# A change to a kernel

A Trainium2 kernel in raw Bass. Each change is traced through the code before it is run; then its result is given, and at the end why.

## The inputs

From the reference program:

~~~python
kernel_name = 'mk_conv_preact_d2_conv_nchw32_r4_d6d470'
~~~

The reference program's inputs, by name, type and shape:

~~~text
x: float32 [8, 32, 64, 64]
L0_conv_W_ih_f: float32 [64, 32]
L0_conv_W_hh_f: float32 [64, 16]
L0_conv_b_ih_f: float32 [64]
L0_conv_b_hh_f: float32 [64]
L0_conv_W_ih_b: float32 [64, 32]
L0_conv_W_hh_b: float32 [64, 16]
L0_conv_b_ih_b: float32 [64]
L0_conv_b_hh_b: float32 [64]
L0_conv_W_lin: float32 [32, 32]
L0_conv_b_lin: float32 [32]
L1_conv_conv_w: float32 [32, 32, 3, 3]
L1_conv_conv_b: float32 [32]
L1_conv_offx_dw_w: float32 [32, 1, 3, 3]
L1_conv_offx_dw_b: float32 [32]
L1_conv_offx_bn_g: float32 [32]
L1_conv_offx_bn_b: float32 [32]
L1_conv_offx_pw_w: float32 [9, 32, 1, 1]
L1_conv_offx_pw_b: float32 [9]
L1_conv_offy_dw_w: float32 [32, 1, 3, 3]
L1_conv_offy_dw_b: float32 [32]
L1_conv_offy_bn_g: float32 [32]
L1_conv_offy_bn_b: float32 [32]
L1_conv_offy_pw_w: float32 [9, 32, 1, 1]
L1_conv_offy_pw_b: float32 [9]
L1_conv_dscx_w: float32 [32, 32, 9]
L1_conv_dscy_w: float32 [32, 32, 9]
L1_conv_fus_w: float32 [32, 96, 1, 1]
L1_conv_fus_bn_g: float32 [32]
L1_conv_fus_bn_b: float32 [32]
~~~

## The kernel

This version passes the check below. Parts that the changes do not touch are left out, as marked.

~~~python
import concourse.bass as bass
from concourse import mybir
from contextlib import ExitStack
F32 = mybir.dt.float32
BF16 = mybir.dt.bfloat16
P = 128
Q = 4
C = 32
S = 64
PIX = S * S
L = 2 * PIX
HID = 16
K = 9
SEQ = 2 * S
DQ = Q * HID
GROUP = 4
NG = S // GROUP
ROWS = 8
CH = ROWS * S
NCH = L // CH
PAD = S + 2
PARTS = 3
NOFF = Q * K
ONE_ROW = PARTS * NOFF
NROW = ONE_ROW + 2
HROWS = ROWS // 2
SL = HROWS * S
NSEL = Q * 4 + 2
GN_EPS = 1e-5
BN_EPS = 1e-5
GN1, GN2, BNX, BNY, BNF = range(5)
(V_BLIN, V_CONVB, V_FG, V_FB, V_G1, V_G2) = range(6)
V_DWB, V_BNG, V_BNB, V_PWB = 6, 8, 10, 12
V_DW = 14
NVEC = V_DW + 18
def build(nc, x, wx, whh, wlin, gate_bias, gate_ind, cw, fus, dsc, pw, dm, vec, avg, sel, pos, out):
    ACT = mybir.ActivationFunctionType
    ALU = mybir.AluOpType
    AX = mybir.AxisListType
    ds = bass.ds
    ctx = ExitStack()
    with ctx:
        def sb(name, shape, dt=F32):
            return ctx.enter_context(nc.sbuf_tensor(name, shape, dt))
        def sem(name):
            return ctx.enter_context(nc.semaphore(name))
        xs = sb("xs", [P, L])
        img = sb("img", [P, 2 * PAD * PAD])
# ... lines 49 to 52 left out
        vecs = sb("vecs", [P, NVEC])
# ... lines 54 to 63 left out
        psum = ctx.enter_context(nc.psum_tensor("psum", [P, 8 * CH], F32))
        ps = [psum[:, i * CH:(i + 1) * CH] for i in range(8)]
# ... lines 66 to 72 left out
        def region(n):
            nonlocal o
            o += n
            return wide[:, o - n:o]
# ... lines 77 to 94 left out
        h_x = wide[:, 0:L]
        h_y = wide[:, L:2 * L]
        hxv = h_x.rearrange("p (b h w) -> p b h w", b=2, h=S)
        hyv = h_y.rearrange("p (b h w) -> p b h w", b=2, h=S)
        hv = (hxv, hyv)
        o = 0
        wm = region(2 * Q * K * C).rearrange("p (a q n) -> p a q n", a=2, q=Q)
        xc = region(2 * SL).rearrange("p (a n) -> p a n", a=2)
        vt = region(2 * 4 * Q * SL).rearrange("p (a k q n) -> p a k q n", a=2, k=4, q=Q)
        v8 = region(2 * 2 * SL).rearrange("p (a q n) -> p a q n", a=2, q=2)
        yt = region(2 * Q * HROWS * P).rearrange("p (a q r m) -> p a q r m", a=2, q=Q, r=HROWS)
        assert o <= 2 * L
        fin = h_y
        of = offs[:, :].bitcast(F32)
        stats_y = of[:, 0:2 * NCH * 6].rearrange("p (n s) -> p n s", s=6)
        cw_s = of[:, 0:K * P].rearrange("p (k m) -> p k m", k=K)
        cwf = of[:, K * P:2 * K * P].rearrange("p (k m) -> p k m", k=K)
        fus_s = of[:, 2 * K * P:2 * K * P + P]
        dmask = seq[0:ONE_ROW + 1, L:L + NROW].bitcast(BF16).rearrange("p (a n) -> p a n", a=2)
        ob = [offs[:, a * L:(a + 1) * L] for a in range(2)]
        x_in = [sem(f"x_in{b}") for b in range(2)]; lstm_in = sem("lstm_in"); conv_in = sem("conv_in"); misc_in = sem("misc_in")
        pos_in = sem("pos_in"); dmask_in = sem("dmask_in"); act_turn = sem("act_turn"); stored = sem("stored")
        mean_in = sem("mean_in"); mean_out = sem("mean_out"); dev_in = sem("dev_in")
        var_out = sem("var_out"); sqrt_in = sem("sqrt_in"); sqrt_out = sem("sqrt_out")
        norm_done = sem("norm_done"); link = sem("link")
        xg_ready = sem("xg_ready"); gb_ready = sem("gb_ready")
        gates_ready = [sem(f"gates_ready{b}") for b in range(2)]
        sig_ready = [sem(f"sig_ready{b}") for b in range(2)]
        prod_ready = [sem(f"prod_ready{b}") for b in range(2)]
        c_ready = [sem(f"c_ready{b}") for b in range(2)]
        tc_ready = [sem(f"tc_ready{b}") for b in range(2)]
        h_ready = [sem(f"h_ready{b}") for b in range(2)]
        xst_ready = sem("xst_ready"); x_used = sem("x_used"); h_stored = sem("h_stored"); hf_stored = sem("hf_stored"); pool_turn = sem("pool_turn"); h_last = sem("h_last")
        pe_turn = sem("pe_turn")
        lin_ready = sem("lin_ready"); x1_ready = sem("x1_ready")
        fuse_mm = sem("fuse_mm"); zeroed = sem("zeroed"); fuse_ev = sem("fuse_ev"); pool_chain = sem("pool_chain")
        pad_zero = sem("pad_zero"); pad_ready = [sem(f"pad_ready{b}") for b in range(2)]
        conv_mm = sem("conv_mm"); conv_ev = sem("conv_ev")
        dw_done = sem("dw_done"); relu_done = sem("relu_done")
        off_mm = sem("off_mm"); part1 = sem("part1"); rest1 = sem("rest1")
        part2 = sem("part2"); rest2 = sem("rest2"); part3 = sem("part3")
        relu_v = sem("relu_v"); part1_v = sem("part1_v"); part2_v = sem("part2_v"); part3_v = sem("part3_v")
        rows_set = sem("rows_set")
        wm_zero = sem("wm_zero"); wm_ready = sem("wm_ready"); y8_zero = sem("y8_zero")
        xc_ready = sem("xc_ready"); d_ready = sem("d_ready"); d_read = sem("d_read"); v_ready = sem("v_ready")
        y_ready = sem("y_ready"); y_read = sem("y_read"); y8_ready = sem("y8_ready"); y8_read = sem("y8_read")
        out_ready = sem("out_ready"); out_read = sem("out_read"); fin_relu = sem("fin_relu"); fin_ready = sem("fin_ready")
        def pad_rows(b, row, dy, dx, n):
            return pad[:, b, ds(row + dy, n), dx:dx + S]
        def stream_gates(b, j):
            c0 = (4 * (j // GROUP) + 2 * b) * CH
            return psum[:, c0:c0 + 2 * CH].rearrange("p (g f t) -> p g f t", g=4, f=GROUP)[:, :, j % GROUP]
        UNROLL = 2 * GROUP
        ACT_UNROLL = 2 * UNROLL
        HATS = 9
        def hat_tile(par, i):
            return v8[:, par, :, :] if i == 8 else vt[:, par, i // 2, 2 * (i % 2):2 * (i % 2) + 2, :]
        HAT_STEP = (0, 1, 3, 4, 6, 7, 9, 10, 12)
        D_BANK, Y_BANK, Y8_BANK, O_BANK = (0, 1, 2), (3, 4), 5, (6, 7)
        ND = 3
        NORM_BANK = 7
        CONV_SPLIT = 1
        block = ctx.enter_context(nc.Block())
        @block.sync
        def _(sp):
# ... lines 160 to 164 left out
            sp.dma_start(wlin_s, wlin).then_inc(lstm_in, 16)
            sp.wait_ge(lin_ready, NCH)
            sp.dma_start(dmask, dm.bitcast(BF16)).then_inc(dmask_in, 16)
            sp.wait_ge(conv_ev, 2 + NCH)
            for a in range(2):
                sp.dma_start(ob[a][ONE_ROW + 1:ONE_ROW + 2, :], pos.bitcast(BF16)).then_inc(pos_in, 16)
# ... lines 171 to 177 left out
            sp.wait_ge(stored, 16 * 8 * Q)
        @block.gpsimd
        def _(pool):
            chain = [0]
            def step(ins):
                chain[0] += 1
                ins.then_inc(pool_chain, 1)
                pool.wait_ge(pool_chain, chain[0])
            nc.gpsimd.memset(y8[:, :, :, :, :], 0.0).then_inc(y8_zero, 1)
            nc.gpsimd.memset(gc, 0.0)
            nc.gpsimd.memset(hst, 0.0).then_inc(zeroed, 1)
            nc.gpsimd.nop().then_inc(h_stored, 2)
            def stage_x(rows, rows_b, par):
                nc.gpsimd.tensor_copy(xst[:, par, 0].rearrange("p f (b t) -> p f b t", b=2),
                                      xg[:, :, rows, :].rearrange("p b f t -> p f b t"))
                nc.gpsimd.tensor_copy(xst[:, par, 1, ::-1].rearrange("p f (b t) -> p f b t", b=2),
                                      xg[:, :, rows_b, :].rearrange("p b f t -> p f b t")).then_inc(xst_ready, 1)
            def store_h(rows, rows_b, par, count, stores, staged):
                for b in range(2):
                    pool.wait_ge(h_ready[b], count)
                pool.wait_ge(xst_ready, staged)
                pool.sem_inc(pool_turn, 1)
                tile = hst[:, par * GROUP:(par + 1) * GROUP]
                nc.gpsimd.tensor_copy(hall[0:DQ, rows].rearrange("p f b t -> p f (b t)"), tile[0:DQ]).then_inc(hf_stored, 1)
                pool.wait_ge(hf_stored, stores)
                pool.sem_inc(pool_turn, 1)
                nc.gpsimd.tensor_copy(hall[DQ:P, rows_b].rearrange("p f b t -> p f (b t)"), tile[DQ:P, ::-1]
                                      ).then_inc(h_stored, 1)
            pool.wait_ge(xst_ready, 1)
            stage_x(ds(GROUP, GROUP), ds(S - 2 * GROUP, GROUP), 1)
            with pool.Fori(0, NG // 2 - 1) as it:
                for par in range(2):
                    pool.wait_ge(x_used, it * 2 + (par + 1))
                    pool.wait_ge(h_stored, it * 2 + (par + 2))
                    pool.sem_inc(pool_turn, 1)
                    stage_x(ds(it * (2 * GROUP) + (par + 2) * GROUP, GROUP),
                            ds(it * (-2 * GROUP) + (S - (par + 3) * GROUP), GROUP), par)
                    store_h(ds(it * (2 * GROUP) + par * GROUP, GROUP),
                            ds(it * (-2 * GROUP) + (S - (par + 1) * GROUP), GROUP), par,
                            it * (2 * GROUP) + ((par + 1) * GROUP + 1), it * 2 + (par + 1), it * 2 + (par + 3))
            store_h(ds(S - 2 * GROUP, GROUP), ds(GROUP, GROUP), 0, S - GROUP + 1, NG - 1, NG)
            pool.wait_ge(h_stored, 2 + NG - 1)
            pool.wait_ge(x_used, NG)
            nc.gpsimd.memset(pad[:, :, 0:PAD:PAD - 1, :], 0.0).then_inc(pad_zero, 1)
            nc.gpsimd.memset(pad[:, :, 1:1 + S, 0:PAD:PAD - 1], 0.0).then_inc(pad_zero, 1)
            pool.wait_ge(part3, NCH // 2)
            step(nc.gpsimd.memset(wm, 0.0))
            for a in range(2):
                for q in range(Q):
                    s_ = slice(C * q, C * q + C)
                    w3 = wc[s_, a, :].rearrange("p (k o) -> p k o", k=K)
                    nc.gpsimd.tensor_copy(wm[s_, a, q, 0:P].rearrange("p (k o) -> p k o", k=4), w3[:, 0:8:2, :])
                    nc.gpsimd.tensor_copy(wm[s_, a, q, P:2 * P].rearrange("p (k o) -> p k o", k=4), w3[:, 1:8:2, :])
                    last = nc.gpsimd.tensor_copy(wm[s_, a, q, 2 * P:2 * P + C], w3[:, 8, :])
            last.then_inc(wm_ready, 1)
            pool.wait_ge(wm_ready, 1)
            def chunk(a, b, r, g, fresh):
                for par in range(2):
                    if not fresh:
                        pool.wait_ge(y8_ready, r * 2 + (2 * g + par - 1))
                    r4 = ds(r * ROWS + (1 + HROWS * par), HROWS)
                    src = pad[:, b, r4, 1:1 + S] if a == 0 else pad[:, b, 1:1 + S, r4].rearrange("p h w -> p w h")
                    nc.gpsimd.tensor_copy(xc[:, par, :].rearrange("p (r n) -> p r n", r=HROWS), src).then_inc(xc_ready, 1)
            for a in range(2):
                for b in range(2):
                    g0 = a * NCH + b * 8
                    if g0 == 0:
                        chunk(a, b, 0, 0, True)
                    with pool.Fori(1 if g0 == 0 else 0, 8) as r:
                        chunk(a, b, r, g0, False)
        @block.scalar
        def _(act):
            act.dma_start(vecs[:, :], vec).then_inc(misc_in, 16)
            act.dma_start(avgs[:, :, :], avg).then_inc(misc_in, 16)
            act.dma_start(gb_f, gate_bias).then_inc(lstm_in, 16)
            act.dma_start(gi_b, gate_ind.bitcast(BF16)).then_inc(lstm_in, 16)
            def norm_sqrt(i, n):
                act.wait_ge(sqrt_in, i + 1)
                nc.scalar.activation(nt[:, 3, 0:n], nt[:, 2, 0:n], ACT.Sqrt).then_inc(sqrt_out, 1)
            norm_sqrt(GN1, 2)
            act.wait_ge(norm_done, GN1 + 1)
            nc.scalar.activation(xg[:, 1], xv[:, 1], ACT.Identity, bias=coef[:, GN1, 1, 1:2],
                                 scale=coef[:, GN1, 0, 1:2]).then_inc(xg_ready, 1)
            act.dma_start(dsc_s, dsc).then_inc(conv_in, 16)
            act.dma_start(f23_s[:, 0:3, :], fus[1]).then_inc(conv_in, 16)
            act.dma_start(cw_s, cw).then_inc(conv_in, 16)
            act.dma_start(fus_s, fus[0]).then_inc(conv_in, 16)
            act.dma_start(pws[:, :, :], pw).then_inc(conv_in, 16)
            act.dma_start(sels[:, :, :], sel.bitcast(BF16)).then_inc(conv_in, 16)
            def gate_functions(b, j, count):
                act.wait_ge(gates_ready[b], count)
                gates = stream_gates(b, j)
                nc.scalar.activation(sifo[:, b].rearrange("p (g n) -> p g n", g=3), gates[:, 1:4], ACT.Sigmoid)
                nc.scalar.activation(gc[:, b, 0:S], gates[:, 0], ACT.Tanh).then_inc(sig_ready[b], 1)
            def cell_tanh(b, count):
                act.wait_ge(c_ready[b], count)
                nc.scalar.activation(tc_[:, b], gc[:, b, S:2 * S], ACT.Tanh).then_inc(tc_ready[b], 1)
            def act_step(j, count):
                for b in range(2):
                    gate_functions(b, j, count)
                    cell_tanh(b, count)
            with act.Fori(0, S // ACT_UNROLL) as it:
                for st in range(ACT_UNROLL):
                    act_step(st % UNROLL, it * ACT_UNROLL + (st + 1))
            for a in range(2):
                act.wait_ge(fuse_mm, a + 1)
                nc.scalar.activation(wc[:, a, :], ps[a][:, 0:K * C], ACT.Copy, scale=-1.0).then_inc(fuse_ev, 1)
            act.wait_ge(fuse_mm, 3)
            for n in range(3):
                m = min(4, K - 4 * n) * P
                last = nc.scalar.activation(of[:, K * P + 4 * P * n:K * P + 4 * P * n + m], ps[(2, 3, 6)[n]][:, 0:m], ACT.Copy)
            nc.scalar.activation(cbias, ps[6][:, P:P + 1], ACT.Copy).then_inc(fuse_ev, 1)
            norm_sqrt(GN2, 2)
            act.wait_ge(norm_done, GN2 + 1)
            act.wait_ge(pad_zero, 2)
            nc.scalar.activation(pad[:, 1, 1:1 + S, 1:1 + S], xv[:, 1], ACT.Identity, bias=coef[:, GN2, 1, 1:2],
                                 scale=coef[:, GN2, 0, 1:2]).then_inc(pad_ready[1], 1)
            def relu(a):
                act.wait_ge(norm_done, BNX + a + 1)
                for n in range(4 - 2 * a):
                    v = wide[:, a * L + n * (L // 4):a * L + (n + 1) * (L // 4)]
                    nc.scalar.activation(v, v, ACT.Relu, bias=coef[:, BNX + a, 1, 0:1],
                                         scale=coef[:, BNX + a, 0, 0:1]).then_inc(relu_done, 1)
            nc.scalar.nop().then_inc(conv_ev, 2)
            def conv_out(lo, hi):
                with act.Fori(lo, hi) as it:
                    for par in range(2):
                        act.wait_ge(conv_mm, it * 2 + (par + 1))
                        nc.scalar.activation(acc[:, ds(it * (2 * CH) + par * CH, CH)], ps[par][:, :], ACT.Identity,
                                             bias=cbias[:, 0:1]).then_inc(conv_ev, 1)
            conv_out(0, NCH // 4 + CONV_SPLIT)
            norm_sqrt(BNX, 1)
            relu(0)
            conv_out(NCH // 4 + CONV_SPLIT, NCH // 2)
            for a in range(2):
                if a == 1:
                    norm_sqrt(BNY, 1)
                    relu(1)
                for b in range(2):
                    for ready, done in ((off_mm, part1), (rest1, part2), (rest2, part3)):
                        for n in range(4 - 2 * a):
                            act.wait_ge(ready, 4 * (2 * a + b) + n + 1)
                            nc.scalar.activation(ob[a][0:ONE_ROW + 1, b * PIX + n * 2 * CH:b * PIX + (n + 1) * 2 * CH],
                                                 psum[0:ONE_ROW + 1, n * 2 * CH:(n + 1) * 2 * CH], ACT.Identity,
                                                 bias=vecs[0:ONE_ROW + 1, V_PWB + a:V_PWB + a + 1]).then_inc(done, 1)
            with act.Fori(0, 2 * NCH) as g:
                for par in range(2):
                    for i in range(HATS):
                        act.wait_ge(d_ready, g * (2 * HATS) + (par * HATS + i + 1))
                        nc.scalar.activation(hat_tile(par, i), ps[D_BANK[i % ND]].rearrange("p (q n) -> p q n", q=2),
                                             ACT.Abs).then_inc(d_read, 1)
            norm_sqrt(BNF, 1)
            act.wait_ge(norm_done, BNF + 1)
            for c in range(8):
                v = ds(c * (L // 8), L // 8)
                nc.scalar.activation(fin[:, v], acc[:, v], ACT.Relu, bias=coef[:, BNF, 1, 0:1],
                                     scale=coef[:, BNF, 0, 0:1]).then_inc(fin_relu, 1)
        @block.vector
        def _(dve):
            chain = [0]
            def step(ins):
                chain[0] += 1
                ins.then_inc(link, 1)
                dve.wait_ge(link, chain[0])
            def norm(i, n, eps, gamma, beta):
# ... lines 343 to 345 left out
                sc, sh = coef[:, i, 0, 0:n], coef[:, i, 1, 0:n]
                gm, gv = ps[NORM_BANK][:, 0:n], ps[NORM_BANK][:, 8:8 + n]
                v.tensor_copy(t[0], m).then_inc(mean_in, 1)
                dve.wait_ge(mean_out, i + 1)
                step(v.tensor_copy(t[6], gm))
                step(v.tensor_tensor(t[1], m, t[6], ALU.subtract))
                step(v.tensor_tensor(t[1], t[1], t[1], ALU.mult))
                v.tensor_tensor(t[1], t[1], var, ALU.add).then_inc(dev_in, 1)
                dve.wait_ge(var_out, i + 1)
                v.tensor_scalar(t[2], gv, float(eps), None, ALU.add).then_inc(sqrt_in, 1)
                dve.wait_ge(sqrt_out, i + 1)
                step(v.reciprocal(t[4], t[3]))
# ... lines 358 to 369 left out
                dve.wait_ge(norm_done, i + 1)
            def stats_of(src, b, lo=0, hi=NCH // 2):
                for r in range(lo, hi):
                    n = b * (NCH // 2) + r
                    last = nc.vector.bn_stats(stats[:, n, :], src(b, r))
                return last
            def aggregate(n):
                for j in range(n):
                    k = NCH // n
                    last = nc.vector.bn_aggr(mv[:, j, :], stats[:, j * k:(j + 1) * k, :])
                step(last)
# ... lines 381 to 388 left out
            nc.vector.tensor_scalar(xg[:, 0], xv[:, 0], coef[:, GN1, 0, 0:1], coef[:, GN1, 1, 0:1],
                                    ALU.mult, ALU.add).then_inc(xg_ready, 1)
            dve.wait_ge(lstm_in, 16 * 5)
            step(nc.vector.tensor_tensor(gb_r, gb_f[:, 0, :], gb_f[:, 1, :], ALU.add))
# ... lines 393 to 395 left out
            nc.vector.scalar_tensor_tensor(gb_b, gb_2, vecs[0:12, V_G2:V_G2 + 1], gb_r,
                                           ALU.mult, ALU.add).then_inc(gb_ready, 1)
            dve.wait_ge(xg_ready, 2)
            nc.vector.tensor_copy(xst[:, 0, 0].rearrange("p f (b t) -> p f b t", b=2),
# ... lines 400 to 403 left out
            for b in range(2):
                nc.vector.nop().then_inc(h_ready[b], 1)
            def cell(b, count):
                dve.wait_ge(sig_ready[b], count)
                nc.vector.tensor_tensor(prod[:, b], sifo[:, b, 0:2 * S], gc[:, b], ALU.mult).then_inc(prod_ready[b], 1)
                dve.wait_ge(prod_ready[b], count)
                nc.vector.tensor_tensor(gc[:, b, S:2 * S], prod[:, b, 0:S], prod[:, b, S:2 * S], ALU.add
                                        ).then_inc(c_ready[b], 1)
            def hidden(b, j, count, group=None):
                if group is not None:
                    dve.wait_ge(h_stored, group)
                dve.wait_ge(tc_ready[b], count)
                nc.vector.tensor_tensor(hst[:, j, b * S:(b + 1) * S], sifo[:, b, 2 * S:3 * S], tc_[:, b], ALU.mult
                                        ).then_inc(h_ready[b], 1)
            def dve_step(j, count, group):
                for b in range(2):
                    cell(b, count)
                    hidden(b, j, count, group if b == 0 and j % GROUP == 0 else None)
            with dve.Fori(0, S // UNROLL) as it:
                for st in range(UNROLL):
                    dve_step(st, it * UNROLL + (st + 1), it * 2 + (st // GROUP + 1))
            for b in range(2):
                dve.wait_ge(h_ready[b], S + 1)
# ... lines 427 to 430 left out
            def stats_x1(c):
                dve.wait_ge(x1_ready, 4 + 4 * (c + 1))
                for b in range(2):
                    last = nc.vector.bn_stats(stats[:, b * (NCH // 2) + c, :], flat(xs)(b, c))
                return last
            nc.vector.nop().then_inc(x1_ready, 4)
            for n in range(NCH):
                dve.wait_ge(lin_ready, n + 1)
                for b in range(2):
                    xr = xv[:, b, 4 * n:4 * n + 4, :]
                    nc.vector.scalar_tensor_tensor(
                        xr, ps[4 + n % 2][:, :].rearrange("p (f b t) -> p b f t", f=4, b=2)[:, b],
                        vecs[:, V_BLIN:V_BLIN + 1], xr, ALU.add, ALU.add).then_inc(x1_ready, 1)
                if n % 2 == 0 and n > 0:
                    stats_x1(n // 2 - 1)
            dve.wait_ge(x1_ready, 4 + 2 * NCH)
            step(stats_x1(NCH // 2 - 1))
            aggregate(2)
            norm(GN2, 2, GN_EPS, None, None)
            dve.wait_ge(pad_zero, 2)
            nc.vector.tensor_scalar(pad[:, 0, 1:1 + S, 1:1 + S], xv[:, 0], coef[:, GN2, 0, 0:1],
                                    coef[:, GN2, 1, 0:1], ALU.mult, ALU.add).then_inc(pad_ready[0], 1)
            for a in range(2):
                for t in range(9):
                    for b in range(2):
                        src = pad_rows(b, 0, t // 3, t % 3, S)
                        w = vecs[:, V_DW + 9 * a + t:V_DW + 9 * a + t + 1]
                        if t == 0:
                            if a == 0:
                                dve.wait_ge(pad_ready[b], 1)
                            ins = nc.vector.tensor_scalar(hv[a][:, b], src, w, vecs[:, V_DWB + a:V_DWB + a + 1],
                                                          ALU.mult, ALU.add)
                        else:
                            dve.wait_ge(dw_done, 18 * a + 2 * t + b - 1)
                            ins = nc.vector.scalar_tensor_tensor(hv[a][:, b], src, w, hv[a][:, b], ALU.mult, ALU.add)
                        ins.then_inc(dw_done, 1)
                dve.wait_ge(dw_done, 18 * (a + 1))
                h = (h_x, h_y)[a]
                stats_of(flat(h), 0)
                step(stats_of(flat(h), 1))
                aggregate(1)
                norm(BNX + a, 1, BN_EPS, vecs[:, V_BNG + a:V_BNG + a + 1], vecs[:, V_BNB + a:V_BNB + a + 1])
            step(nc.vector.tensor_scalar(hv[1][:, 1], hv[1][:, 1], coef[:, BNY, 0, 0:1], coef[:, BNY, 1, 0:1],
                                         ALU.mult, ALU.add))
            nc.vector.tensor_scalar(hv[1][:, 1], hv[1][:, 1], 0.0, None, ALU.max).then_inc(relu_v, 1)
            for b in range(2):
                for ready, done in ((off_mm, part1_v), (rest1, part2_v), (rest2, part3_v)):
                    for n in range(2, 4):
                        dve.wait_ge(ready, 4 * (2 + b) + n + 1)
                        nc.vector.tensor_scalar(ob[1][0:ONE_ROW + 1, b * PIX + n * 2 * CH:b * PIX + (n + 1) * 2 * CH],
                                                psum[0:ONE_ROW + 1, n * 2 * CH:(n + 1) * 2 * CH],
                                                vecs[0:ONE_ROW + 1, V_PWB + 1:V_PWB + 2], None, ALU.add).then_inc(done, 1)
            nc.vector.nop().then_inc(out_read, 2)
            dve.wait_ge(y8_zero, 1)
            def hats(r, g, par):
                for i in range(HATS):
                    v = hat_tile(par, i)
                    dve.wait_ge(d_read, r * (2 * HATS) + (g * 2 * HATS + par * HATS + i + 1))
                    nc.vector.tensor_scalar(v, v, 1.0, 1.0, ALU.min, ALU.subtract).then_inc(v_ready, 1)
                    if i % 2 == 1 and i > 1:
                        evac_y(r, g, par, i // 2 - 1)
                evac_y(r, g, par, 3)
                dve.wait_ge(y8_ready, r * 2 + (2 * g + par + 1))
                for e in range(2):
                    last = nc.vector.tensor_copy(
                        y8[S * e:S * e + S, par, e:Q:2, :, :],
                        ps[Y8_BANK][S * e:S * e + S, 0:2 * HROWS * C].rearrange("p (q r m) -> p q r m", q=2, r=HROWS))
                last.then_inc(y8_read, 1)
            def evac_y(r, g, par, q):
                dve.wait_ge(y_ready, r * (2 * Q) + (g * 2 * Q + par * Q + q + 1))
                nc.vector.tensor_copy(yt[:, par, q, :, :], ps[Y_BANK[q % 2]].rearrange("p (r m) -> p r m", r=HROWS)
                                      ).then_inc(y_read, 1)
            def sums_of(a, b, r, par):
                r4 = ds(r * ROWS + HROWS * par, HROWS)
                return accv[:, b, r4, :] if a == 0 else accv[:, b, :, r4].rearrange("p h w -> p w h")
            def gather(a, b, r, par, count, before=None):
                dve.wait_ge(out_ready, count)
                if before is not None:
                    dve.wait_ge(out_read, count + 1)
                v = sums_of(a, b, r, par)
                nc.vector.tensor_tensor(v, ps[O_BANK[par]][:, 0:SL].rearrange("p (r n) -> p r n", r=HROWS), v,
                                        ALU.add).then_inc(out_read, 1)
                if before is not None:
                    slot_stats(*before)
            def slot_stats(b, r, par):
                return nc.vector.bn_stats(stats_y[:, ds(r * 2 + (b * NCH + par), 1), :].rearrange("p o s -> p (o s)"),
                                          sums_of(1, b, r, par))
            dve.wait_ge(part3, NCH // 2 + 4)
            for a in range(2):
                for b in range(2):
                    g0 = a * NCH + b * 8
                    def chunk(r, rprev, ahead):
                        hats(r, g0, 0)
                        if ahead:
                            gather(a, b, rprev, 1, r * 2 + 2 * g0, (b, rprev, 0) if a == 1 else None)
                        elif g0:
                            last = (g0 // 8 - 1) % 2
                            gather((g0 // 8 - 1) // 2, last, 7, 1, 2 * g0, (last, 7, 0) if g0 > NCH else None)
                        hats(r, g0, 1)
                        gather(a, b, r, 0, r * 2 + (2 * g0 + 1),
                               None if a == 0 else (b, rprev, 1) if ahead else (0, 7, 1) if b == 1 else None)
                    chunk(0, None, False)
                    with dve.Fori(1, 8) as r:
                        chunk(r, r - 1, True)
            gather(1, 1, 7, 1, 2 * 2 * NCH, (1, 7, 0))
            dve.wait_ge(out_read, 2 + 2 * 2 * NCH)
            step(slot_stats(1, 7, 1))
            step(nc.vector.bn_aggr(mv[:, 0, :], stats_y))
            norm(BNF, 1, BN_EPS, vecs[:, V_FG:V_FG + 1], vecs[:, V_FB:V_FB + 1])
            for c in range(8):
                v = ds(c * (L // 8), L // 8)
                dve.wait_ge(fin_relu, c + 1)
                nc.vector.tensor_tensor(fin[:, v], fin[:, v], xs[:, v], ALU.add).then_inc(fin_ready, 1)
        @block.tensor
        def _(pe):
            mm = nc.tensor.matmul
            def norm_mm(i, n):
                m = avgs[:, 0 if i <= GN2 else 1, :]
                pe.wait_ge(mean_in, i + 1)
                mm(ps[NORM_BANK][:, 0:n], m, nt[:, 0, 0:n], start=True, stop=True).then_inc(mean_out, 1)
                pe.wait_ge(dev_in, i + 1)
                mm(ps[NORM_BANK][:, 8:8 + n], m, nt[:, 1, 0:n], start=True, stop=True).then_inc(var_out, 1)
            pe.wait_ge(misc_in, 32)
            norm_mm(GN1, 2)
            def gates_x(b, g, par, group):
                bank = ps[4 * par + 2 * b + g // 2]
                if b == 0 and g == 0:
                    pe.wait_ge(xst_ready, group)
                if g % 2 == 0:
                    mm(bank[:, :], gb_b, gi_b[:, g * GROUP * S:(g + 2) * GROUP * S], start=True, stop=False)
                for d in range(2):
                    last = mm(bank[DQ * d:DQ * d + DQ, (g % 2) * GROUP * S:(g % 2 + 1) * GROUP * S], wx_s[:, d, g, :],
                              xst[:, par, d, :, b * S:(b + 1) * S], start=False, stop=(g % 2 == 1))
                if b == 1 and g == 3:
                    last.then_inc(x_used, 1)
            def gates_h(b, j, count):
                pe.wait_ge(h_ready[b], count)
                pe.sem_inc(pe_turn, 1)
                gates = stream_gates(b, j)
                for g in range(4):
                    for d in range(2):
                        half = slice(DQ * d, DQ * d + DQ)
                        last = mm(gates[half, g], whh_s[:, g, half],
                                  hst[:, (j - 1) % UNROLL, b * S:(b + 1) * S], start=False, stop=True,
                                  skip_group_check=True)
                last.then_inc(gates_ready[b], 1)
# ... lines 577 to 581 left out
            def pe_step(j, count, group):
                for b in range(2):
                    gates_h(b, j, count)
                    if group is not None:
                        gates_x(b, j % GROUP, 1 - j // GROUP, group)
# ... lines 587 to 593 left out
            def fuse(t):
                for a in range(2):
                    last = mm(ps[a][:, t * C:(t + 1) * C], dsc_s[:, a, t, :], f23_s[:, a, :], start=(t == 0), stop=(t == K - 1))
                    if t == K - 1:
                        last.then_inc(fuse_mm, 1)
                mm(ps[(2, 3, 6)[t // 4]][:, (t % 4) * P:(t % 4 + 1) * P], cw_s[:, t, :], fus_s, start=(t % 4 == 0),
                   stop=(t % 4 == 3))
# ... lines 601 to 603 left out
            for n in range(NCH):
                pe.wait_ge(x1_ready, 2 * n + 2)
                mm(ps[4 + n % 2], wlin_s, seq[:, n * 4 * SEQ:(n + 1) * 4 * SEQ], start=True, stop=True).then_inc(lin_ready, 1)
                if 1 <= n <= K:
                    fuse(n - 1)
            mm(ps[6][:, P:P + 1], fus_s, vecs[:, V_CONVB:V_CONVB + 1], start=False, stop=True).then_inc(fuse_mm, 1)
            norm_mm(GN2, 2)
            pe.wait_ge(fuse_ev, 3)
            def conv(b, lo, hi):
                pe.wait_ge(pad_ready[b], 1)
                with pe.Fori(lo, hi) as it:
                    for par in range(2):
                        pe.wait_ge(conv_ev, it * 2 + (8 * b + par + 1))
                        for t in range(9):
                            last = mm(ps[par], cwf[:, t, :], pad_rows(b, it * (2 * ROWS) + ROWS * par, t // 3, t % 3, ROWS),
                                      start=(t == 0), stop=(t == 8))
                        last.then_inc(conv_mm, 1)
# ... lines 621 to 624 left out
            def part_wait(ready, ready_v, a, b, n):
                if a == 1 and n >= 2:
                    pe.wait_ge(ready_v, 2 * b + n - 1)
                elif a == 1:
                    pe.wait_ge(ready, 8 + 2 * b + n + 1)
                else:
                    pe.wait_ge(ready, 4 * b + n + 1)
            pe.wait_ge(conv_ev, 2 + NCH)
            pe.wait_ge(dmask_in, 16)
            for a in range(2):
                if a == 1:
                    pe.wait_ge(part3, NCH // 2)
                    norm_mm(BNY, 1)
                for b in range(2):
                    if a == 1 and b == 1:
                        pe.wait_ge(relu_v, 1)
                    else:
                        pe.wait_ge(relu_done, 4 * a + 2 * b + 2)
                    for n in range(8):
                        if n % 2 == 0:
                            if a == 1 and b == 1:
                                part_wait(part3, part3_v, a, 0, n // 2)
                            elif b == 1:
                                pe.wait_ge(part3, n // 2 + 1)
                        r0 = slice(n * ROWS, (n + 1) * ROWS)
                        rhs = hv[a][:, b, r0, :] if a == 0 else hv[a][:, b, :, r0].rearrange("p h w -> p w h")
                        last = mm(ps[n][0:NROW, :], pws[:, a, :], rhs, start=True, stop=True)
                        if n % 2 == 1:
                            last.then_inc(off_mm, 1)
                    for m, (ready, ready_v, done) in enumerate(((part1, part1_v, rest1), (part2, part2_v, rest2))):
                        for n in range(8):
                            if n % 2 == 0:
                                part_wait(ready, ready_v, a, b, n // 2)
                            last = mm(ps[n][0:NROW, :], dmask[:, m, :],
                                      ob[a][0:ONE_ROW + 1, b * PIX + n * CH:b * PIX + (n + 1) * CH],
                                      start=False, stop=True, skip_group_check=True)
                            if n % 2 == 1:
                                last.then_inc(done, 1)
            def dist(s, slots, par, off, i):
                if not (isinstance(s, int) and (s + slots) * HATS + i < ND):
                    pe.wait_ge(d_read, s * HATS + (slots * HATS + i - ND + 1))
                for e in range(2):
                    k = 4 * Q + e if i == 8 else 4 * (2 * (i % 2) + e) + i // 2
                    last = mm(ps[D_BANK[i % ND]][:, e * SL:(e + 1) * SL], sels[:, k, :], offs[0:NROW, off],
                              start=(e == 0), stop=(e == 1))
                last.then_inc(d_ready, 1)
            def project(a, s, slots, par, q, r):
                x_r = xc[:, par, r * S:(r + 1) * S]
                if r == 0 and not (isinstance(s, int) and (s + slots) * Q + q < 2):
                    pe.wait_ge(y_read, s * Q + (slots * Q + q - 1))
                for e in range(2):
                    last = mm(ps[Y_BANK[q % 2]][S * e:S * e + S, r * P:(r + 1) * P], x_r, wm[:, a, q, e * P:(e + 1) * P],
                              start=(r == 0), stop=(r == HROWS - 1))
                if r == HROWS - 1:
                    last.then_inc(y_ready, 1)
            def project_last(a, s, slots, par, q, r):
                x_r = xc[:, par, r * S:(r + 1) * S]
                if q == 0 and r == 0 and not (isinstance(s, int) and s + slots < 1):
                    pe.wait_ge(y8_read, s + slots)
                e, n = q % 2, (q // 2) * HROWS + r
                last = mm(ps[Y8_BANK][S * e:S * e + S, n * C:(n + 1) * C], x_r, wm[:, a, q, 2 * P:2 * P + C],
                          start=(n == 0), stop=(n == 2 * HROWS - 1))
                if q == Q - 1 and r == HROWS - 1:
                    last.then_inc(y8_ready, 1)
            GROUPS = HROWS * 5
            STEPS = Q * HROWS
            LAG = 2
            LEAD = 4
            def product(par, group):
                r, k = group // 5, group % 5
                cols = slice(r * S, (r + 1) * S)
                for q in range(Q):
                    w, v = ((y8[:, par, q, r, :], v8[:, par, q // 2, cols]) if k == 4 else
                            (yt[:, par, q, r, k * C:(k + 1) * C], vt[:, par, k, q, cols]))
                    last = mm(ps[O_BANK[par]][C * q:C * q + C, cols], w, v, start=(group == 0), stop=(group == GROUPS - 1))
                if group == GROUPS - 1:
                    last.then_inc(out_ready, 1)
            def slot(a, s, slots, par, off):
                for i in range(STEPS):
                    if off is not None:
                        nslots = 0 if slots is None else slots + 1
                        if i == 0:
                            pe.wait_ge(xc_ready, s + (nslots + 1))
                        if i in HAT_STEP:
                            dist(s, nslots, 1 - par, off, HAT_STEP.index(i))
                        project(a, s, nslots, 1 - par, i // HROWS, i % HROWS)
                        for j in range(i - LAG, i - LAG + 1 if i < STEPS - 1 else STEPS):
                            if j >= 0:
                                project_last(a, s, nslots, 1 - par, j // HROWS, j % HROWS)
                    if slots is not None and i >= LEAD:
                        if i == LEAD:
                            pe.wait_ge(v_ready, s * HATS + (slots + 1) * HATS)
                            pe.wait_ge(y_read, s * Q + (slots + 1) * Q)
                            pe.wait_ge(y8_read, s + (slots + 1))
                            pe.wait_ge(out_read, s + (slots + 1))
                        j, n = i - LEAD, STEPS - LEAD
                        for group in range(j * GROUPS // n, (j + 1) * GROUPS // n):
                            product(par, group)
            pe.wait_ge(pos_in, 32)
            part_wait(part3, part3_v, 1, 1, 1)
            part_wait(part3, part3_v, 1, 1, 3)
            pe.wait_ge(wm_ready, 1)
            for a in range(2):
                s0 = 2 * a * NCH
                slot(a, s0, None, 1, ds(a * L, SL))
                with pe.Fori(0, NCH - 1) as g:
                    for par in range(2):
                        slot(a, g * 2, s0 + par, par, ds(g * CH + (a * L + (par + 1) * SL), SL))
                slot(a, 2 * NCH - 2, s0, 0, ds(a * L + L - SL, SL))
                slot(a, 2 * NCH - 2, s0 + 1, 1, None)
            norm_mm(BNF, 1)
def layout(inputs):
    import numpy as np
    f = np.float32
    g = {k: np.asarray(v) for k, v in inputs.items()}
# ... lines 740 to 814 left out
    pos = np.tile(np.arange(S), L // S)[None].astype(f)
# ... lines 816 to 818 left out
def kernel(**inputs):
# ... lines 820 to 825 left out
    for name, a in layout(inputs).items():
        a = _np.ascontiguousarray(a)
        arrays[f"in_{name}_dram"] = a
        args[name] = nc.dram_tensor(f"in_{name}_dram", a.shape, _mybir.dt.from_np(a.dtype), kind="ExternalInput").ap()
    args["fus"] = (args["fus"], args.pop("f23"))
    out = nc.dram_tensor("out_0_dram", (2 * Q, C, S, S), _mybir.dt.float32, kind="ExternalOutput").ap()
# ... lines 832 to 835 left out
~~~

## The check

Each version is built for the chip and then run in the instruction-level simulator with its race detector on. The run must end, and the outputs must be finite and agree with the reference within bounds. A version can fail by a data race, a semaphore race, a deadlock, NaN or inf, wrong values, a read of memory that it has not written, or a refusal by the build. The simulator fills memory that was never written with NaN and refuses most reads of bytes that still belong to an earlier tile.

## Change 1, to the kernel above

~~~diff
--- before.py
+++ after.py
@@ -111,6 +111,7 @@
         cwf = of[:, K * P:2 * K * P].rearrange("p (k m) -> p k m", k=K)
         fus_s = of[:, 2 * K * P:2 * K * P + P]
         dmask = seq[0:ONE_ROW + 1, L:L + NROW].bitcast(BF16).rearrange("p (a n) -> p a n", a=2)
+        dwp = of[:, L // 2:L // 2 + (K - 1) * CH].rearrange("p (t n) -> p t n", t=K - 1)
         ob = [offs[:, a * L:(a + 1) * L] for a in range(2)]
         x_in = [sem(f"x_in{b}") for b in range(2)]; lstm_in = sem("lstm_in"); conv_in = sem("conv_in"); misc_in = sem("misc_in")
         pos_in = sem("pos_in"); dmask_in = sem("dmask_in"); act_turn = sem("act_turn"); stored = sem("stored")
@@ -130,7 +131,7 @@
         fuse_mm = sem("fuse_mm"); zeroed = sem("zeroed"); fuse_ev = sem("fuse_ev"); pool_chain = sem("pool_chain")
         pad_zero = sem("pad_zero"); pad_ready = [sem(f"pad_ready{b}") for b in range(2)]
         conv_mm = sem("conv_mm"); conv_ev = sem("conv_ev")
-        dw_done = sem("dw_done"); relu_done = sem("relu_done")
+        dw_done = sem("dw_done"); dwp_ready = sem("dwp_ready"); dwp_used = sem("dwp_used"); relu_done = sem("relu_done")
         off_mm = sem("off_mm"); part1 = sem("part1"); rest1 = sem("rest1")
         part2 = sem("part2"); rest2 = sem("rest2"); part3 = sem("part3")
         relu_v = sem("relu_v"); part1_v = sem("part1_v"); part2_v = sem("part2_v"); part3_v = sem("part3_v")
@@ -220,6 +221,15 @@
             pool.wait_ge(x_used, NG)
             nc.gpsimd.memset(pad[:, :, 0:PAD:PAD - 1, :], 0.0).then_inc(pad_zero, 1)
             nc.gpsimd.memset(pad[:, :, 1:1 + S, 0:PAD:PAD - 1], 0.0).then_inc(pad_zero, 1)
+            nc.gpsimd.nop().then_inc(dwp_used, K - 1)
+            with pool.Fori(0, NCH // 2) as c:
+                for t in range(1, K):
+                    pool.wait_ge(dwp_ready, c * (K - 1) + t)
+                    pool.wait_ge(dwp_used, c * (K - 1) + (K - 1 + t - 1))
+                    pool.sem_inc(pool_turn, 1)
+                    h = h_y[:, ds(c * CH + PIX, CH)]
+                    nc.gpsimd.tensor_tensor(h, h, dwp[:, t - 1], ALU.add).then_inc(dwp_used, 1)
+            pool.wait_ge(dwp_used, (K - 1) * (1 + NCH // 2))
             pool.wait_ge(part3, NCH // 2)
             step(nc.gpsimd.memset(wm, 0.0))
             for a in range(2):
@@ -299,12 +309,25 @@
                     nc.scalar.activation(v, v, ACT.Relu, bias=coef[:, BNX + a, 1, 0:1],
                                          scale=coef[:, BNX + a, 0, 0:1]).then_inc(relu_done, 1)
             nc.scalar.nop().then_inc(conv_ev, 2)
+            def dw_product(c, t):
+                w = vecs[:, V_DW + 9 + t:V_DW + 10 + t]
+                src = pad_rows(1, c * ROWS, t // 3, t % 3, ROWS)
+                if t == 0:
+                    nc.scalar.activation(h_y[:, ds(c * CH + PIX, CH)].rearrange("p (h w) -> p h w", h=ROWS), src, ACT.Identity,
+                                         bias=vecs[:, V_DWB + 1:V_DWB + 2], scale=w)
+                else:
+                    act.wait_ge(dwp_used, c * (K - 1) + t)
+                    act.sem_inc(act_turn, 1)
+                    nc.scalar.activation(dwp[:, t - 1].rearrange("p (h w) -> p h w", h=ROWS), src, ACT.Copy, scale=w
+                                         ).then_inc(dwp_ready, 1)
             def conv_out(lo, hi):
                 with act.Fori(lo, hi) as it:
                     for par in range(2):
                         act.wait_ge(conv_mm, it * 2 + (par + 1))
                         nc.scalar.activation(acc[:, ds(it * (2 * CH) + par * CH, CH)], ps[par][:, :], ACT.Identity,
                                              bias=cbias[:, 0:1]).then_inc(conv_ev, 1)
+                        for t in ((0, 1, 2, 3, 4), (5, 6, 7, 8))[par]:
+                            dw_product(it, t)
             conv_out(0, NCH // 4 + CONV_SPLIT)
             norm_sqrt(BNX, 1)
             relu(0)
@@ -452,7 +475,7 @@
                                     coef[:, GN2, 1, 0:1], ALU.mult, ALU.add).then_inc(pad_ready[0], 1)
             for a in range(2):
                 for t in range(9):
-                    for b in range(2):
+                    for b in range(2 - a):
                         src = pad_rows(b, 0, t // 3, t % 3, S)
                         w = vecs[:, V_DW + 9 * a + t:V_DW + 9 * a + t + 1]
                         if t == 0:
@@ -461,10 +484,12 @@
                             ins = nc.vector.tensor_scalar(hv[a][:, b], src, w, vecs[:, V_DWB + a:V_DWB + a + 1],
                                                           ALU.mult, ALU.add)
                         else:
-                            dve.wait_ge(dw_done, 18 * a + 2 * t + b - 1)
+                            dve.wait_ge(dw_done, 18 * a + (2 - a) * (t - 1) + b + 1)
                             ins = nc.vector.scalar_tensor_tensor(hv[a][:, b], src, w, hv[a][:, b], ALU.mult, ALU.add)
                         ins.then_inc(dw_done, 1)
-                dve.wait_ge(dw_done, 18 * (a + 1))
+                dve.wait_ge(dw_done, 18 + 9 * a)
+                if a == 1:
+                    dve.wait_ge(dwp_used, (K - 1) * (1 + NCH // 2))
                 h = (h_x, h_y)[a]
                 stats_of(flat(h), 0)
                 step(stats_of(flat(h), 1))
@@ -494,7 +519,7 @@
                 for e in range(2):
                     last = nc.vector.tensor_copy(
                         y8[S * e:S * e + S, par, e:Q:2, :, :],
-                        ps[Y8_BANK][S * e:S * e + S, 0:2 * HROWS * C].rearrange("p (q r m) -> p q r m", q=2, r=HROWS))
+                        ps[Y8_BANK][S * e:S * e + S, 0:2 * HROWS * C].rearrange("p (r q m) -> p q r m", q=2, r=HROWS))
                 last.then_inc(y8_read, 1)
             def evac_y(r, g, par, q):
                 dve.wait_ge(y_ready, r * (2 * Q) + (g * 2 * Q + par * Q + q + 1))
@@ -677,18 +702,18 @@
                               start=(r == 0), stop=(r == HROWS - 1))
                 if r == HROWS - 1:
                     last.then_inc(y_ready, 1)
-            def project_last(a, s, slots, par, q, r):
+            def project_last(a, s, slots, par, r):
                 x_r = xc[:, par, r * S:(r + 1) * S]
-                if q == 0 and r == 0 and not (isinstance(s, int) and s + slots < 1):
+                if r == 0 and not (isinstance(s, int) and s + slots < 1):
                     pe.wait_ge(y8_read, s + slots)
-                e, n = q % 2, (q // 2) * HROWS + r
-                last = mm(ps[Y8_BANK][S * e:S * e + S, n * C:(n + 1) * C], x_r, wm[:, a, q, 2 * P:2 * P + C],
-                          start=(n == 0), stop=(n == 2 * HROWS - 1))
-                if q == Q - 1 and r == HROWS - 1:
+                for e in range(2):
+                    last = mm(ps[Y8_BANK][S * e:S * e + S, r * 2 * C:(r + 1) * 2 * C], x_r, wm[:, a, e:Q:2, 2 * P:2 * P + C],
+                              start=(r == 0), stop=(r == HROWS - 1))
+                if r == HROWS - 1:
                     last.then_inc(y8_ready, 1)
             GROUPS = HROWS * 5
             STEPS = Q * HROWS
-            LAG = 2
+            LAST_TAP = 3
             LEAD = 4
             def product(par, group):
                 r, k = group // 5, group % 5
@@ -708,9 +733,8 @@
                         if i in HAT_STEP:
                             dist(s, nslots, 1 - par, off, HAT_STEP.index(i))
                         project(a, s, nslots, 1 - par, i // HROWS, i % HROWS)
-                        for j in range(i - LAG, i - LAG + 1 if i < STEPS - 1 else STEPS):
-                            if j >= 0:
-                                project_last(a, s, nslots, 1 - par, j // HROWS, j % HROWS)
+                        if i % HROWS == LAST_TAP:
+                            project_last(a, s, nslots, 1 - par, i // HROWS)
                     if slots is not None and i >= LEAD:
                         if i == LEAD:
                             pe.wait_ge(v_ready, s * HATS + (slots + 1) * HATS)
~~~

### Trace

1. The hunks in order.
 - `dwp` is a new view of `of[:, L // 2:...]`, 8 slots of 512 fp32 columns on all partitions.
 - New semaphores are `dwp_ready` and `dwp_used`.
 - GpSimd gets a seeding `nop`, a loop of 8 trips by 8 adds into the second half of `h_y`, and a closing wait.
 - ScalarE gets `dw_product`, called after each `conv_out` evacuation; it reads `pad[:, 1]` and writes `h_y` or `dwp`.
 - VectorE does only b = 0 for a = 1; the `dw_done` counts change and a `dwp_used` wait is added.
 - The evacuation of PSUM bank 5 reads `(r q m)` instead of `(q r m)`.
 - `project_last` writes two q per matmul and drops its q argument.
 - `LAG` gives way to `LAST_TAP = 3`, and the call site becomes one call per four steps.

2. Size and place of `dwp`. L = 2·4096 = 8192, CH = 512, NCH = 16 and K = 9. `dwp` covers `of` columns 4096 to 8191. The live views at the front of `of` are `cw_s` 0..1151, `cwf` 1152..2303 and `fus_s` 2304..2431, so the convolution weights are untouched. `stats_y` takes 0..191. These are clear of the new slots.

3. What else lies over columns 4096..8191? `ob[a]` is `offs[:, a * L:(a + 1) * L]` and `of` is the fp32 bitcast of `offs`. The declaration of `offs` is left out, but `ob[a]` receives `pos.bitcast(BF16)` and multiplies against the BF16 `dmask`, which points to bf16. Then `ob[1]` is bf16 columns 8192..16383, the same bytes as fp32 columns 4096..8191. `dwp` and `ob[1]` therefore coincide in every partition. Each writer of `ob[1]` has to be ordered against `dwp`.

4. The compute writers of `ob[1]`. ScalarE writes it for a = 1 after `norm_sqrt(BNY, 1)` and `relu(1)`, and VectorE writes it after `off_mm` for a = 1. `norm(BNY)` on VectorE comes after `dve.wait_ge(dwp_used, (K - 1) * (1 + NCH // 2))`, which is 72 = 8 + 64, so every GpSimd read of `dwp` is over. Those writers are ordered.

5. The DMA writer of `ob[1]`. Sync runs `sp.wait_ge(conv_ev, 2 + NCH)`, then `sp.dma_start(ob[a][ONE_ROW + 1:ONE_ROW + 2, :], pos.bitcast(BF16))` for a = 0 and 1. ONE_ROW = 3·36 = 108, so the destination is partition 109, the whole row. `dwp` also contains partition 109. When does `conv_ev` reach 18? The `nop` gives 2 and the 16 evacuations give 16. The last is `it` = 7, par = 1, whose activation on `acc` carries `.then_inc(conv_ev, 1)`.

6. What does ScalarE do after that increment? The added loop follows the activation: `for t in ((0, 1, 2, 3, 4), (5, 6, 7, 8))[par]: dw_product(it, t)`. On the last trip this is c = 7, t = 5..8, and each writes `dwp[:, t - 1]`, slots 4..7, or `of` columns 6144..8191, on all 128 partitions. These four writes come after the increment that releases the DMA. GpSimd then reads slots 4..7, and perhaps earlier ones, for c = 7.

7. Is there any other order between them? Before t = 5, ScalarE waits `dwp_used >= 7·8 + 5 = 61`, which only GpSimd raises. GpSimd waits on `dwp_ready` and `dwp_used`. Neither waits on `pos_in`; the printed wait on it is `pe.wait_ge(pos_in, 32)`, far later. Sync waits on neither `dwp_ready` nor `dwp_used` in the printed lines between the `conv_ev` wait and the two DMAs. So the DMA write of partition 109 of `ob[1]` and four ScalarE writes of that partition are unordered, and so are the DMA write and the GpSimd reads. In the kernel before the change nothing wrote `dwp`, and `conv_ev` at 18 was late enough. The overlap exists on every schedule. Whichever write lands last, either the position row or a product on partition 109 is damaged.

8. A second ordering on ScalarE. `dw_product(0, 0)` reads `pad_rows(1, 0, ...)`, whose interior ScalarE wrote in the activation with `.then_inc(pad_ready[1], 1)`. Is there a wait on `pad_ready[1]` on this path? ScalarE waits `conv_mm >= 1`. The first convolution on TensorE waits `pad_ready[b]` with b = 0, raised by VectorE (the calls of `conv` are left out). ScalarE has no wait of its own on `pad_ready[1]`. The Trainium skill's VectorE page says a same-engine read after write needs a semaphore, citing a ScalarE case as well. One activation on `acc` stands between, which on the chip may be enough, but no semaphore orders the pair. This is a second possible race.

9. The handshake counts. GpSimd seeds `dwp_used` to 8. At c = 0, t = 1 it waits `dwp_ready >= 1` and `dwp_used >= 8`; at c = 7, t = 8 it waits 64 and 71. ScalarE reusing slot t − 1 at trip c waits c·8 + t, which is the count after add t of trip c − 1 (8 + (c − 1)·8 + t). At c = 3, t = 4 both are 28. The counts agree, and only GpSimd increments `dwp_used`, so no cycle and no mixed increments appear. The t = 0 write to `h_y` precedes t = 1 on the same in-order engine, and t = 1's increment is what GpSimd waits for.

10. The `dw_done` counts. For a = 0 the wait is 2(t − 1) + b + 1 = 2t + b − 1, as before. For a = 1 it is 18 + t: t = 1 needs 19, met by t = 0. The final waits are 18 and 27, equal to the increments. VectorE writes `hv[1][:, 0]`, columns 0..4095 of `h_y`, and the others write 4096..8191, so they are disjoint.

11. Bank 5. For each r and e the matmul writes columns r·64..r·64+63 with q in {e, e + 2}, m inside. The evacuation `(r q m)` with q = 2 reads the same layout into `y8[..., e:Q:2, :, :]`. `start` at r = 0 acts in partitions 0..63 for e = 0 and 64..127 for e = 1, separate quadrants. Calls happen at i = 3, 7, 11, 15 with r = 0..3, and `y8_ready` rises once per slot, after `project` at i = 15. This hunk keeps its values and its order.

12. Legality. The new GpSimd operands are all SBUF, and ScalarE writes fp32 into SBUF with a per-partition scale. Nothing here meets a printed hardware rule against it.

13. Weighing. The arithmetic, the counts and the bank 5 rewrite hold. The position-row DMA, released by the sixteenth evacuation, overlaps the last four `dwp` writes and their reads with nothing between them, and is certain on every schedule. The missing wait behind the `pad[:, 1]` read may be reported even earlier, and it is the same kind of fault. The forecast is a data race, with wrong values only as its consequence.

Verdict before the run: it fails with a data race (chance of passing: 4 in 100).

### Result

The version failed with a data race.

~~~text
RaceCondition: Single-core race (core 0)
READ(img) without proper synchronization with prior op WRITE(img) which is Activation instruction #404, but this READ is only synchronized with Activation instructions through #403.
Prior Instruction I-726 : ACT Activation wait:S[pad_zero]>=2 out=[dt.float32@img_set+4423:[[8712, 128], [66, 64], [1, 64]]] in=[dt.float32@xs_set+4096:[[8192, 128], [1, 4096]], dt.float32@small_set+27:[[41, 128], [1, 1]], dt.float32@small_set+25:[[41, 128], [1, 1]], 0] func=ActivationFunctionType.Identity  update:S[pad_ready1]++1
Current Instruction I-763 : ACT Activation out=[dt.float32@wide_set:R[Activation_tmp_761][[16384, 128], [1, 512]]] in=[dt.float32@img_set:R[Activation_tmp_753][[8712, 128], [66, 8], [1, 64]], dt.float32@vecs_set+7:[[32, 128], [1, 1]], dt.float32@vecs_set+23:[[32, 128], [1, 1]], 0] func=ActivationFunctionType.Identity 
~~~

## Trying a fix

Step 8 found it: prior I-726, Activation #404, writes `pad[:, 1]` in `img`; current I-763 is the `t == 0` read, `vecs` column 23, synchronized only through #403. ScalarE needs `pad_ready[1]` once before `conv_out`. Step 7's unordered position DMA needs `dwp_used` at 72.

~~~diff
--- before.py
+++ after.py
@@ -168,4 +168,5 @@
             sp.dma_start(dmask, dm.bitcast(BF16)).then_inc(dmask_in, 16)
             sp.wait_ge(conv_ev, 2 + NCH)
+            sp.wait_ge(dwp_used, (K - 1) * (1 + NCH // 2))
             for a in range(2):
                 sp.dma_start(ob[a][ONE_ROW + 1:ONE_ROW + 2, :], pos.bitcast(BF16)).then_inc(pos_in, 16)
@@ -310,4 +311,5 @@
                                          scale=coef[:, BNX + a, 0, 0:1]).then_inc(relu_done, 1)
             nc.scalar.nop().then_inc(conv_ev, 2)
+            act.wait_ge(pad_ready[1], 1)
             def dw_product(c, t):
                 w = vecs[:, V_DW + 9 + t:V_DW + 10 + t]
~~~

`pad_ready[1]` is raised earlier on ScalarE itself, so its wait cannot block and orders every later product read. The Sync wait for 8 + 64 = 72 follows all adds, hence all `dwp` writes and reads; those adds do not depend on `pos_in`. Neither wait closes a cycle. The remaining risk is a hidden conflict where `h_y` or `dwp` overlaps a left-out view, but the printed orderings favour passing. Chance of passing: 85 in 100.

The patched version passed the check.

The run shows that the kernel with both waits passes the check; it was not run on a chip. The try's "its wait cannot block" is right only in that the wait cannot deadlock: ScalarE does pause there until the activation that writes `pad[:, 1]` has completed. The `pad_ready[1]` wait cures the reported fault and keeps the whole change. No run kept the `pad_ready[1]` wait and left out the `dwp_used` wait, so the need for the latter rests on the code. The `dwp_used` wait gives up any overlap of both `pos` transfers with the last adds, though the one into `ob[0]` does not touch `dwp`.

## Why change 1 failed

The rule that decides the case is the message's: program order between two ScalarE activations does not count as completion. The Trainium skill's VectorE page says a same-engine read after write needs a semaphore, as step 8 says, though it reports that one intervening VectorE operation removed the stale read, which the message does not credit here. Before the change, VectorE read image 1 in its a = 0 pass behind `dve.wait_ge(pad_ready[b], 1)`, and its a = 1 pass followed that wait.

On a chip, harm from this pair is unclear: one `acc` activation stands between write and read, and the page reports that an intervening operation removed staleness for VectorE.

The trace in hindsight. Step 8 named the reported pair, and step 13 allowed that it "may be reported even earlier"; the ranking put the position-row DMA first instead.

Step 7 is false in "either the position row or a product on partition 109 is damaged": a DMA that lands after GpSimd's last read of `dwp` damages neither.

The missing order itself stands in the code, but no run reported it, and the patched version waits on both semaphores, so its pass does not show whether the check would have reported the DMA. The overlap in step 3 rests on the unprinted declaration of `offs`, and step 8 on the unprinted calls of `conv`.

The patched version keeps the handshake and the bank 5 rewrite, which supports steps 9, 10 and 11.

To carry over. When work moves to another engine, list the waits the old engine held on each operand, and check that the new engine has its own or is ordered through another engine's waits, even for data it wrote itself, where an explicit drain serves too. When scratch reuses a later buffer, check that at least one wait or explicit drain ahead of each write of that buffer, a DMA included, can pass only after the last scratch access to the bytes it writes.
